# A change to a kernel

A Trainium2 kernel in raw Bass. Each change is traced through the code before it is run; then its result is given, and at the end why.

## The inputs

From the reference program:

~~~python
kernel_name = 'mk_gps_d1_gnn_r8_de25e9'
~~~

The reference program's inputs, by name, type and shape:

~~~text
x: float32 [2500, 256]
src: int32 [80000]
dst: int32 [80000]
L0_gnn_W_l: float32 [256, 256]
L0_gnn_W_r: float32 [256, 256]
L0_gnn_att: float32 [4, 64]
L0_gnn_bias: float32 [256]
L0_gnn_gamma: float32 [256]
L0_gnn_beta: float32 [256]
L0_mix_W_qk: float32 [2, 256, 256]
L0_mix_b_qk: float32 [2, 256]
L0_mix_W_v: float32 [256, 256]
L0_mix_b_v: float32 [256]
L0_mix_gamma: float32 [256]
L0_mix_beta: float32 [256]
L0_ffn_gate_w: float32 [256, 8]
L0_ffn_gate_b: float32 [8]
L0_ffn_w1: float32 [8, 256, 1024]
L0_ffn_b1: float32 [8, 1024]
L0_ffn_w2: float32 [8, 1024, 256]
L0_ffn_b2: float32 [8, 256]
~~~

## The kernel

This version passes the check below. Parts that the changes do not touch are left out, as marked.

~~~python
from contextlib import ExitStack
import concourse.bass as bass
from concourse import mybir
F32 = mybir.dt.float32
BF16 = mybir.dt.bfloat16
I32 = mybir.dt.int32
I16 = mybir.dt.int16
U32 = mybir.dt.uint32
ALU = mybir.AluOpType
ACT = mybir.ActivationFunctionType
AX = mybir.AxisListType
P = 128
NODES, DIM = 2500, 256
HEADS, HEAD = 4, 64
EDGES = 80000
TILES = -(-NODES // P)
# ... lines 17 to 20 left out
PASSES = -(-NODES // SPAN)
SUBS = GROUPS + PASSES
G = 4
QUADS = SUBS // G
RUN = 8
SUBS_RUN = RUN * G
RUNS = QUADS // RUN
RING = 2 * RUN
TURNS = QUADS // RING
CHUNKS = -(-SUBS // P)
SUBS_PAD = CHUNKS * P
QUAD_EDGES = G * P
ROW = DIM + HEADS
ROW3 = 3 * DIM
# ... lines 35 to 39 left out
assert GROUPS * P == EDGES and QUADS * G == SUBS and RUNS * RUN == QUADS and TURNS * RING == QUADS
BIG = 1e30
EXPERTS, FF = 8, 1024
CAP = -(-5 * NODES // (4 * EXPERTS))
FCH = FF // P
CT = -(-CAP // 4)
CTS = [CT, CT, CT, CAP - 3 * CT]
# ... lines 47 to 53 stand in the diff
def settle(eng, m):
    eng.sem_inc(m.met, 1)
class Chain:
    def __init__(self, eng, sem, base):
        self.eng, self.sem, self.base, self.n = eng, sem, base, 0
    def step(self, ins, settled=None):
# ... lines 60 to 62 left out
        if settled:
            settle(self.eng, settled)
# ... lines 65 to 68 left out
def sem_set(nc, ctx, prefix, names):
    sems = {}
    for name in names.split():
        if name[-1] == "*":
            sems[name[:-1]] = [semaphore(nc, ctx, f"{prefix}_{name[:-1]}{i}") for i in range(2)]
        else:
            sems[name] = semaphore(nc, ctx, f"{prefix}_{name}")
    return sems
def semaphore(nc, ctx, name):
    if isinstance(ctx, list):
        ctx.append(nc.alloc_semaphore(name=name))
        return ctx[-1]
    return ctx.enter_context(nc.semaphore(name))
# ... lines 82 to 85 left out
def memory(nc, ctx):
    m = Memory()
    def sb(name, shape, dt=F32):
        return ctx.enter_context(nc.sbuf_tensor(name, shape, dt))
    def dram(name, shape, dt=F32):
        return nc.dram_tensor(name, shape, dt, kind="Internal").ap()
# ... lines 92 to 107 left out
    m.links = sb("links", [1, 4, SUBS_PAD], BF16)
    m.keep = sb("keep_cols", [P, QUADS])
    m.final = sb("final_rows", [P, TILES], I32)
    m.bank = [ctx.enter_context(nc.psum_tensor(f"bank{i}", [P, 512], F32)) for i in range(8)]
# ... lines 112 to 116 left out
    m.constants = ctx.enter_context(nc.semaphore("constants"))
    m.prepared = ctx.enter_context(nc.semaphore("prepared"))
    m.weights_in = [ctx.enter_context(nc.semaphore(f"weights_in{q}")) for q in range(2)]
    m.met = ctx.enter_context(nc.semaphore("met"))
    m.loaded = [ctx.enter_context(nc.semaphore(f"att_loaded{r}")) for r in range(4)]
    m.gathered = [ctx.enter_context(nc.semaphore(f"att_gathered{r}")) for r in range(RING)]
    m.shifted = ctx.enter_context(nc.semaphore("lam_shifted"))
    m.d_xl = dram("d_xl", (PAD, ROW))
    m.d_xr = dram("d_xr", (PAD, ROW3), BF16)
# ... lines 126 to 132 stand in the diff
        return ctx.enter_context(nc.sbuf_tensor(name, shape, dt))
# ... lines 134 to 141 stand in the diff
    m.key_max = sb("lambda_key_max", [P, DIM])[:, :]
    m.drow = sb("e_drow", [P, 4, QUAD_EDGES], BF16)
    m.xr = sb("e_xr", [P, 4, ROW3], BF16)
    m.used = [0, 0]
def ring_view(m, half, partitions, *shape, dt=F32):
# ... lines 147 to 149 left out
    at = m.used[half]
    m.used[half] += n
    assert m.used[half] <= EARLY * G * ROW
    flat = m.ring[:, half * EARLY * G:(half + 1) * EARLY * G, :].rearrange("p n c -> p (n c)")
    view = flat[0:partitions, at:at + n]
# ... lines 155 to 162 stand in the diff
    m.w1 = sb("w1_rows", [P, 2, 2, FF])
    m.w2 = sb("w2_rows", [P, 2, FCH, DIM])
    m.b1 = sb("b1_cols", [P, 2, FCH])
    m.b2 = sb("b2_cols", [P, 2, 2])
def rstd_pool(pool, out, var, halves):
    return pool.tensor_tensor(out, var, halves, ALU.pow)
def survey(nc, ctx, m, a):
    sb = lambda name, shape, dt=F32: ctx.enter_context(nc.sbuf_tensor(name, shape, dt))
    s = sem_set(nc, m.front, "sur", "ends att blank ones ident tri ids iotas later zeros half var rstd xn aug chain "
# ... lines 172 to 180 stand in the diff
    eids = sb("p_eids", [P, EXPERTS], I32)
    att_raw = sb("p_att_raw", [P, DIM])
    att_lin = sb("p_att_lin", [P, DIM])
    wa = sb("p_wa", [P, 2, DIM])
# ... lines 185 to 201 left out
    passed = sb("n_passed", [PASSES, 2, SUBS_PAD], BF16)
# ... lines 203 to 230 left out
    links = sb("n_links", [P, 4, CHUNKS])
    links_t = sb("n_links_t", [4 * CHUNKS, P], BF16)
# ... lines 233 to 238 left out
    st = sb("a_st", [P, 2, 4, 6])
    mv = sb("a_mv", [P, TILES, 2])
    ve = sb("a_ve", [P, TILES])
    rs = sb("a_rs", [P, TILES])
# ... lines 243 to 249 stand in the diff
    ps_rk = [m.bank[0], m.bank[1], m.bank[2], m.bank[3]]
    ps_ends = [m.bank[4], m.bank[5]]
    ps_turn = [m.bank[4], m.bank[5]]
    ps_walk = m.bank[6][:, 256:256 + 3 * CHUNKS].rearrange("p (c k) -> p c k", k=3)
# ... lines 254 to 262 left out
    def by_sub(column):
        return column.unsqueeze(2).to_broadcast([P, CHUNKS, P])
    with nc.Block() as block:
        @block.sync
        def _(sp):
# ... lines 268 to 282 left out
            sp.wait_ge(s["blank"], 1)
# ... lines 284 to 286 left out
            for h in range(2):
                for i, vec in ((3, a.b_qk[1, :]), (0, a.mix_gamma), (1, a.mix_beta), (2, a.b_qk[0, :])):
                    sp.dma_start(m.cols[:, h, i:i + 1], vec[h * P:h * P + P].unsqueeze(1)).then_inc(m.constants, 16)
            sp.dma_start(m.bk_row[:, :], a.b_qk[1, :].unsqueeze(0)).then_inc(m.constants, 16)
            sp.dma_start(m.bv[:, :], a.b_v.partition_broadcast(P)).then_inc(m.constants, 16)
            for t, vec in ((m.bias, a.bias), (m.gamma, a.gamma), (m.beta, a.beta)):
                sp.dma_start(t[:, :], vec.partition_broadcast(P)).then_inc(m.constants, 16)
            for h in range(2):
                sp.dma_start(m.gate_w[:, h, :], a.gate_w[h * P:h * P + P, :]).then_inc(m.constants, 16)
# ... lines 296 to 315 stand in the diff
                if n == 14:
                    sp.wait_ge(s["tables"], 2)
                    sp.dma_start(m.d_rows.rearrange("(c p) e -> p c e", p=P), rows[:, :, :]).then_inc(s["stored"], 16)
            sp.wait_ge(s["tables"], 3)
            sp.dma_start(m.links[0:1, :, :].rearrange("o k (c p) -> o (k c) p", p=P), links_t[:, :]).then_inc(s["stored"], 16)
            sp.wait_ge(s["base"], 1)
            for r in range(4):
                sp.wait_ge(stored_r[r], 16)
            sp.wait_ge(s["stored"], 32)
            settle(sp, m)
            for k in range(4):
# ... lines 327 to 337 stand in the diff
                cols = slice(4 * b, 4 * b + 4)
                pool.wait_ge(s["var"], b + 1)
                rstd_pool(pool, rs[:, cols], ve[:, cols], neghalf[:, :]).then_inc(s["rstd"], 1)
            def edges_of(table, out, chunks, landed):
                for c in chunks:
                    pool.indirect_dma_start(out[:, c, :], None, table.rearrange("(g e) -> g e", e=P),
                                            bass.IndirectOffsetOnAxis(ap=row_of[:, c:c + 1], axis=0)).then_inc(landed, 16)
            def first_rows():
                pool.wait_ge(s["taken"], 2)
                for r in range(4):
                    pool.wait_ge(stored_l[r], 16 * FOURS)
                settle(pool, m)
                for i in range(EARLY * G):
                    pool.indirect_dma_start(m.ring[:, i, :], None, m.d_xl, bass.IndirectOffsetOnAxis(
                        ap=m.idx[:, i:i + 1], axis=0)).then_inc(m.gathered[i // G], 16)
            pool.memset(m.ones[:, :], 1.0).then_inc(s["ones"], 1)
            pool.memset(m.ident[:, :], 0.0).then_inc(s["ones"], 1)
            pool.memset(m.x[:, TILES - 1, :], 0.0).then_inc(s["blank"], 1)
# ... lines 356 to 369 left out
            pool.memset(m.keep[:, :], 1.0).then_inc(s["zeros"], 1)
# ... lines 371 to 375 left out
            pool.memset(held[:, :, :], 0.0).then_inc(s["zeros"], 1)
            pool.memset(join[:, :], 0.0).then_inc(s["zeros"], 1)
            roots(1)
            pool.wait_ge(s["places"], 1)
            edges_of(a.src, src_i, range(0, 3), s["fetched"])
            roots(2)
            edges_of(a.src, src_i, range(3, CHUNKS), s["fetched"])
            edges_of(a.dst, dst_i, range(0, 2), s["gathered"])
            roots(3)
            edges_of(a.dst, dst_i, range(2, CHUNKS), s["gathered"])
            roots(4)
# ... lines 387 to 393 stand in the diff
            ch = Chain(dve, s["chain"], 0)
            def variances(b):
                tiles = range(4 * b, 4 * b + 4)
                dve.wait_ge(fill[b], 16 if b < FOURS - 1 else 32)
                for n in tiles:
                    dve.bn_stats(st[:, b % 2, n % 4, :], m.x[:, n, :]).then_inc(s["norm"], 1)
                for n in tiles:
                    dve.wait_ge(s["norm"], 8 * b + n % 4 + 1)
                    dve.bn_aggr(mv[:, n, :], st[:, b % 2, n % 4, :]).then_inc(s["norm"], 1)
                dve.wait_ge(s["norm"], 8 * b + 8)
                dve.tensor_scalar(ve[:, 4 * b:4 * b + 4], mv[:, 4 * b:4 * b + 4, 1], LN_EPS, None, ALU.add).then_inc(s["var"], 1)
            def normals(b):
                dve.wait_ge(s["rstd"], b + 1)
                for n in range(4 * b, 4 * b + 4):
                    dve.tensor_scalar(m.xn[:, n, 0:DIM], m.x[:, n, :], mv[:, n, 0:1], rs[:, n:n + 1],
                                      ALU.subtract, ALU.mult).then_inc(s["xn"], 1)
            def remainder(n):
# ... lines 411 to 420 stand in the diff
                dve.wait_ge(s["keys"], n + 1)
                if n == 0:
                    dve.tensor_copy(m.key_max[:, :], m.keys[:, 0, :]).then_inc(s["peak"], 1)
# ... lines 424 to 426 left out
            def passes():
                dve.wait_ge(s["iotas"], 3)
                dve.tensor_copy(number[:, :], number_i[:, :]).then_inc(s["chain"], 1)
                dve.tensor_scalar(limit[:, :], number_i[:, :], float(SPAN), None, ALU.mult).then_inc(s["chain"], 1)
                dve.tensor_scalar(hit[:, :, :], turn_i[:, :, :], 0.0, None, ALU.is_equal).then_inc(s["chain"], 1)
                dve.tensor_copy(m.lane[:, :], ids[:, 0:1, 0]).then_inc(s["chain"], 1)
                dve.wait_ge(s["ends"], 16)
                dve.tensor_copy(ends[:, :], ends_i[:, :]).then_inc(s["chain"], 1)
                dve.wait_ge(s["chain"], 4)
                dve.tensor_reduce(turn[:, :], hit[:, :, :], AX.X, ALU.add).then_inc(s["chain"], 1)
                dve.tensor_scalar(quadrant[:, :], m.lane[:, :], float(SPAN), None, ALU.is_ge).then_inc(s["chain"], 1)
                dve.wait_ge(s["chain"], 7)
                dve.tensor_copy(lanes[:, :, :], turn[:, :].unsqueeze(2).to_broadcast([PASSES, G, SPAN])).then_inc(s["chain"], 1)
                dve.tensor_copy(pair[:, 1:2], turn[:, 0:1]).then_inc(s["pair"], 1)
                ch.n = 8
            def score_weights():
                dve.wait_ge(s["att"], 16)
                dve.tensor_scalar(att_lin[:, :], att_raw[:, :], 0.2, None, ALU.mult).then_inc(s["scaled"], 1)
                dve.wait_ge(weights[0], 32)
                dve.wait_ge(s["scaled"], 1)
                for h in range(2):
                    dve.tensor_tensor(wa[:, h, :], w_l[:, h, 0:DIM], att_lin[:, :], ALU.mult).then_inc(s["wa"], 1)
                for h in range(2):
                    dve.wait_ge(s["wa"], h + 1)
                    dve.tensor_reduce(w_l[:, h, DIM:ROW], wa[:, h, :].rearrange("p (h c) -> p h c", h=HEADS), AX.X, ALU.add).then_inc(s["aug"], 1)
            def first_subs():
                dve.wait_ge(s["endsps"], 1)
# ... lines 454 to 463 left out
                dve.tensor_scalar(passed[:, 0, :], sub_i[:, :], first_at[:, 0:1], None, ALU.is_ge).then_inc(s["passed"], 1)
                dve.tensor_scalar(passed[:, 1, :], quad_i[:, :], first_at[:, 0:1], None, ALU.is_ge).then_inc(s["passed"], 1)
            def places():
                dve.wait_ge(s["walkps"], 1)
# ... lines 468 to 470 left out
                dve.tensor_scalar(row_of[:, :], place[:, :], float(GROUPS - 1), None, ALU.min).then_inc(s["places"], 1)
            def held_lanes():
                dve.wait_ge(s["walkps"], 2)
                dve.tensor_scalar(m.base[:, :], ps_base, float(LAST_BASE), None, ALU.min).then_inc(s["base"], 1)
                ch.step(dve.tensor_copy(held_at[:, :], ps_held))
                dve.wait_ge(s["zeros"], 1)
                dve.tensor_tensor(m.keep[:, 1:QUADS], held_at[:, 1:QUADS], held_at[:, 0:QUADS - 1], ALU.is_equal)
                ch.step(dve.tensor_scalar(upto[:, :], tile_i[:, :], quadrant[:, 0:1], None, ALU.add))
            def count_quads(b):
                for n in range(4 * b, 4 * b + 4):
                    if n >= 4:
                        dve.wait_ge(s["wa"], 2 + n - 3)
                    dve.tensor_scalar(junk2[:, n % 4, :], held_at[:, :], upto[:, n:n + 1], 0.0, ALU.is_le, ALU.add,
                                      accum_out=times[:, n:n + 1]).then_inc(s["wa"], 1)
            def final_rows():
                dve.tensor_scalar(own[:, :], m.lane[:, 0:1].to_broadcast([P, TILES]), float(-P), None, ALU.add).then_inc(s["wa"], 1)
                dve.wait_ge(s["wa"], 2 + TILES + 1)
                dve.scalar_tensor_tensor(out=m.final[:, :], in0=times[:, :], scalar=float(P), in1=own[:, :],
                                         op0=ALU.mult, op1=ALU.add)
                dve.tensor_scalar(start[:, 0, :], walk[:, 0, :], float(SPAN), None, ALU.mult).then_inc(s["chain"], 1)
                dve.tensor_scalar(start[:, 1, :], walk[:, 2, :], float(LAST_BASE), float(SPAN), ALU.min, ALU.mult).then_inc(s["chain"], 1)
                dve.tensor_scalar(start[:, 2, :], walk[:, 1, :], float(-P), 1.0, ALU.mult, ALU.add).then_inc(s["chain"], 1)
                ch.n += 3
            def fixed_rows():
# ... lines 495 to 498 left out
                dve.tensor_copy(m.tile_ids[:, :, :], ids[:, :, :]).then_inc(s["fixed"], 1)
                dve.tensor_scalar(up[:, :], diag_i[:, :], 1.0, None, ALU.is_equal).then_inc(s["shifts"], 1)
                dve.tensor_scalar(up_first[:, :], diag_i[:, :], float(1 - P), None, ALU.is_equal).then_inc(s["shifts"], 1)
                dve.tensor_scalar(down[:, :], diag_i[:, :], -1.0, None, ALU.is_equal).then_inc(s["shifts"], 1)
                dve.tensor_scalar(down_last[:, :], diag_i[:, :], float(P - 1), None, ALU.is_equal).then_inc(s["shifts"], 1)
                dve.tensor_scalar(inner[:, :], end_i[:, :], 0.0, None, ALU.not_equal).then_inc(s["fixed"], 1)
                dve.wait_ge(s["fixed"], 2)
                dve.tensor_reduce(inner1[:, :], inner[:, :], AX.X, ALU.min).then_inc(s["fixed"], 1)
# ... lines 507 to 512 left out
                dve.tensor_copy(held[:, 0, 1:CHUNKS + 1], dst[:, :, P - 1]).then_inc(s["links"], 1)
                dve.tensor_copy(held[:, 1, 1:CHUNKS + 1], walk[:, 0, :]).then_inc(s["links"], 1)
            def source_rows():
                dve.wait_ge(s["fetched"], 16 * CHUNKS)
                dve.tensor_copy(src[:, :, :], src_i[:, :, :]).then_inc(s["turned"], 1)
            def span_offsets():
                dve.tensor_tensor(rel[:, :, :], dst[:, :, :], by_sub(start[:, 0, :]), ALU.subtract).then_inc(s["chain"], 1)
                dve.tensor_tensor(cyc[:, :, :], dst[:, :, :], by_sub(start[:, 2, :]), ALU.add).then_inc(s["chain"], 1)
# ... lines 521 to 529 left out
                dve.tensor_tensor(cyc[:, :, :], cyc[:, :, :], inside[:, :, :], ALU.mult).then_inc(s["turned"], 1)
                dve.tensor_tensor(rel[:, :, :], dst[:, :, :], by_sub(start[:, 1, :]), ALU.subtract).then_inc(s["chain"], 1)
# ... lines 532 to 534 left out
                dve.tensor_scalar(rel16[:, :, :], rel[:, :, :], -1.0, float(P), ALU.max, ALU.min).then_inc(s["tables"], 1)
                dve.wait_ge(s["zeros"], 4)
                dve.tensor_tensor(rows[:, :, 1:P], dst[:, :, 1:P], dst[:, :, 0:P - 1], ALU.not_equal).then_inc(s["chain"], 1)
# ... lines 538 to 540 left out
                dve.tensor_tensor(single[:, :], dst[:, :, 0], dst[:, :, P - 1], ALU.is_equal).then_inc(s["chain"], 1)
                dve.tensor_tensor(same[:, 0, :], ps_shift[:, 0, :], dst[:, :, 0], ALU.is_equal).then_inc(s["chain"], 1)
                dve.tensor_tensor(same[:, 1, :], ps_shift[:, 1, :], walk[:, 0, :], ALU.is_equal).then_inc(s["chain"], 1)
                ch.n += 3
                dve.wait_ge(s["chain"], ch.n)
                dve.tensor_tensor(join[:, 0:CHUNKS], same[:, 0, :], same[:, 1, :], ALU.mult).then_inc(s["links"], 1)
                dve.tensor_scalar(rows[:, :, 1:P], rows[:, :, 1:P], -BIG, None, ALU.mult).then_inc(s["chain"], 1)
# ... lines 548 to 556 left out
                dve.tensor_copy(m.idx[:, 0:half], ps_turn[0][:, :]).then_inc(s["taken"], 1)
                dve.tensor_copy(m.idx[:, half:SUBS_PAD], ps_turn[1][:, 0:SUBS_PAD - half]).then_inc(s["taken"], 1)
# ... lines 559 to 562 left out
                dve.tensor_tensor(links[:, 0, :], single[:, :], join[:, 0:CHUNKS], ALU.mult).then_inc(s["chain"], 1)
                dve.tensor_copy(links[:, 1, :], join[:, 0:CHUNKS]).then_inc(s["chain"], 1)
                ch.n += 2
                ch.step(dve.tensor_scalar(goes_on[:, :], ps_next, inner1[:, 0:1], None, ALU.mult))
                dve.tensor_tensor(links[:, 2, :], single[:, :], goes_on[:, :], ALU.mult).then_inc(s["chain"], 1)
                dve.tensor_copy(links[:, 3, :], goes_on[:, :]).then_inc(s["chain"], 1)
                ch.n += 2
                dve.wait_ge(s["chain"], ch.n)
                dve.tensor_scalar(links[:, :, :], links[:, :, :], -1.0, BIG, ALU.add, ALU.mult).then_inc(s["links"], 1)
# ... lines 572 to 576 left out
                dve.tensor_copy(links_t[:, :], ps_links).then_inc(s["tables"], 1)
# ... lines 578 to 639 left out
        def _(pe):
# ... lines 641 to 656 left out
            def shifts():
# ... lines 658 to 668 left out
            def turn_lanes():
                pe.wait_ge(s["turned"], 2)
                pe.wait_ge(s["taken"], 2)
                for c in range(CHUNKS):
                    last = pe.transpose(ps_turn[c // 4][:, c % 4 * P:c % 4 * P + P], cyc[:, c, :], m.ident[:, :])
                last.then_inc(s["turnps"], 1)
            def next_joins():
                pe.wait_ge(s["links"], 3)
                pe.matmul(ps_next, down[:, :], join[:, 0:CHUNKS], start=True, stop=False)
                pe.matmul(ps_next, down_last[:, :], join[:, 1:CHUNKS + 1], start=False, stop=True).then_inc(s["shiftps"], 1)
            def turn_links():
                pe.wait_ge(s["links"], 4)
                pe.transpose(ps_links, links[:, :, :].rearrange("p k c -> p (k c)"), m.ident[:, :]).then_inc(s["linksps"], 1)
# ... lines 682 to 695 left out
            def right_product(n):
# ... lines 697 to 699 left out
                if n >= 4:
                    pe.wait_ge(s["rest"], n - 3)
# ... lines 702 to 732 left out
            for n in range(TILES):
                right_product(n)
                if n == 6:
                    shifts()
# ... lines 737 to 744 left out
        def _(act):
            def rows_turned(n):
                act.wait_ge(s["xtps"], n + 1)
                act.copy(m.xnt[:, n, :], ps_x[n % 2][:, 0:DIM]).then_inc(s["xt"], 1)
# ... lines 749 to 760 stand in the diff
                    act.wait_ge(stored_l[n % 4], n // 4 * 16)
                act.copy(xl[:, n % 4, :], ps_l[n % 2][:, 0:ROW]).then_inc(s["xl"], 1)
                act.wait_ge(s["xl"], n + 1)
                settle(act, m)
# ... lines 765 to 776 left out
WEIGH_LAG = RUN + 3
CLOSE_LAG = WEIGH_LAG + 1
SPREAD_LAG = WEIGH_LAG - 1
STORE_LAG = CLOSE_LAG + 4
SHARED = QUADS - WEIGH_LAG
class Quad:
    def __init__(self, turn, slot):
        self.turn, self.slot = turn + slot // RING, slot % RING
        self.k = self.turn * RING + self.slot
        self.at = self.slot % RUN
        self.run = self.turn * 2 + self.slot // RUN
    def ago(self, n):
        return Quad(self.turn, self.slot - n)
    def of(self, n):
        return self.turn * (RING // n) + self.slot // n
    def known(self):
        return isinstance(self.k, int)
    def since(self, first):
        return not self.known() or self.k >= first
    def exists(self):
        return not self.known() or 0 <= self.k < QUADS
def over_quads(eng, body, behind=0):
    for slot in range(RING):
        body(Quad(0, slot))
    with eng.Fori(1, TURNS - 1) as turn:
        for slot in range(RING):
            body(Quad(turn, slot))
    for slot in range(RING + behind):
        body(Quad(TURNS - 1, slot))
# ... lines 806 to 812 stand in the diff
    xl = m.ring
    drow, xr = m.drow, m.xr
    sel = sb("e_sel", [P, 2, QUAD_EDGES], BF16)
    edge = sb("e_edge", [P, 2, G, DIM])
# ... lines 817 to 838 left out
    lam = sb("l_lam", [P, 2, DIM])
# ... lines 840 to 851 left out
    FOURS = TILES // 4
# ... lines 853 to 866 left out
    with nc.Block() as block:
        @block.sync
        def _(sp):
            def load(q):
                r = q.slot % 4
                if q.since(4):
                    sp.wait_ge(s["sel"], q.k - 3)
                    sp.wait_ge(s["edges"], q.k - 3)
                    settle(sp, m)
                base = sp.value_load(m.base[0:1, bass.ds(q.k, 1)], min_val=0, max_val=LAST_BASE)
                sp.dma_start(drow[:, r, :], m.d_rel[bass.ds(q.k * G, G), :].rearrange("g e -> (g e)").partition_broadcast(P)).then_inc(loaded[r], 16)
                sp.dma_start(xr[:, r, :], m.d_xr[bass.ds(base * SPAN, P), :]).then_inc(loaded[r], 16)
            def load_rows(q):
                p = q.slot // RUN
                if q.since(2 * RUN):
                    sp.wait_ge(s["tops"], q.run - 1)
                    settle(sp, m)
                subs = bass.ds(q.run * SUBS_RUN, SUBS_RUN)
                sp.dma_start(rows[:, p, :], m.d_rows[subs, :].unsqueeze(0).to_broadcast([HEADS, SUBS_RUN, ROWS])).then_inc(s["rows"][p], 16)
            def store(q):
                r = q.slot % 4
                sp.wait_ge(s["acc"], q.k + 1)
                settle(sp, m)
                sp.dma_start(m.d_hist[bass.ds(q.k * P, P), :], flat(acc[:, r, :, :])).then_inc(stored[r], 16)
            def reload(b):
                tiles = slice(4 * b, min(4 * b + 4, TILES - 1))
                if b == 0:
                    sp.wait_ge(sl["ctxps"], 1)
# ... lines 895 to 911 stand in the diff
        def _(pool):
            def quad(q):
                p = q.slot // RUN
                if q.at == 0 and not q.known():
                    pool.wait_ge(s["idx"], q.run - 1)
                if q.known() and q.k < EARLY:
                    return
                if q.since(RING):
                    pool.wait_ge(s["prod"], q.k - RING + 1)
                settle(pool, m)
                for g in range(G):
                    at = q.at * G + g
                    column = m.idx[:, q.k * G + g:q.k * G + g + 1] if q.known() else idx[p][:, at:at + 1]
                    pool.indirect_dma_start(xl[:, q.slot * G + g, :], None, m.d_xl, bass.IndirectOffsetOnAxis(
                        ap=column, axis=0)).then_inc(gathered[q.slot], 16)
                if q.known() and q.k == RING - 1:
                    pool.wait_ge(sl["var"], 2)
                    rstd_pool(pool, rs[:, :], ve[:, :], neghalf[:, :]).then_inc(sl["rstd"], 1)
            over_quads(pool, quad)
            pool.wait_ge(sl["mix"], 2)
            pool.tensor_tensor(m.b_mix[:, :], m.b_mix[:, :], m.beta[:, :], ALU.add).then_inc(sl["rowed"], 1)
            pool.wait_ge(sl["rowed"], 1)
            pool.wait_ge(sl["x"], 16 * (FOURS + 1))
            for b in range(FOURS):
                four = m.x[:, 4 * b:4 * b + 4, :]
                pool.tensor_tensor(four, four, m.b_mix[:, :].unsqueeze(1).to_broadcast([P, 4, DIM]), ALU.add)
        @block.vector
        def _(dve):
            dve.tensor_copy(att_relu, m.att_relu[:, :]).then_inc(s["fixed"], 1)
            dve.tensor_copy(lane_up, m.lane_up[:, :]).then_inc(s["fixed"], 1)
# ... lines 942 to 945 left out
            dve.memset(neghalf[:, :], -0.5).then_inc(sl["var"], 1)
            dve.wait_ge(s["init"], 4)
            dve.wait_ge(s["fixed"], 2)
            lamed = Chain(dve, sl["chain"], 0)
            def keys_less(b):
# ... lines 951 to 953 left out
                less = dve.tensor_tensor(keys, keys, ps_shift.unsqueeze(1).to_broadcast([P, 4, DIM]), ALU.add)
                if b < FOURS - 1:
                    less.then_inc(sl["less"], 1)
                else:
                    lamed.step(less)
                    dve.tensor_scalar(m.keys[:, TILES - 1, :], m.keys[:, TILES - 1, :], 0.0, None, ALU.min).then_inc(sl["less"], 1)
            def lambda_rows():
# ... lines 961 to 966 stand in the diff
                    lamed.step(dve.bn_stats(st[:, half, :], lam[:, half, :]), settled=m)
                    lamed.step(dve.bn_aggr(mv[:, half, :], st[:, half, :]))
                dve.tensor_scalar(ve[:, :], mv[:, :, 1], LN_EPS, None, ALU.add).then_inc(sl["var"], 1)
            def lambda_normal():
                dve.wait_ge(sl["rstd"], 1)
                lamed.step(dve.tensor_tensor(sc[:, :], rs[:, :], m.cols[:, :, 0], ALU.mult))
                for half in range(2):
                    lamed.step(dve.tensor_scalar(lam[:, half, :], lam[:, half, :], mv[:, half, 0:1], sc[:, half:half + 1],
                                                 ALU.subtract, ALU.mult))
                    dve.tensor_scalar(lam[:, half, :], lam[:, half, :], m.cols[:, half, 1:2], None, ALU.add).then_inc(sl["bn"], 1)
            def select(q):
                r, b = q.slot % 4, q.slot % 2
                dve.wait_ge(loaded[r], (q.of(4) + 1) * 32)
                if q.since(2):
                    dve.wait_ge(s["edges"], q.k - 1)
                dve.tensor_scalar(sel[:, b, :], drow[:, r, :], m.lane[:, 0:1], None, ALU.is_equal).then_inc(s["sel"], 1)
            def sum_edges(q):
                b = q.slot % 2
                dve.wait_ge(s["edges"], q.k + 1)
                dve.wait_ge(gathered[q.slot], (q.turn + 1) * 64)
                if q.since(2):
# ... lines 988 to 1004 left out
            def spread(q):
                b = q.slot % 2
                if q.since(2):
                    dve.wait_ge(s["agg"], q.k - 1)
                dve.tensor_tensor(selt[:, b, :, :], lane_up.unsqueeze(1).to_broadcast([P, G, P]),
                                  m.cyclic[:, bass.ds(q.k * G, G)].unsqueeze(2).to_broadcast([P, G, P]),
                                  ALU.is_equal).then_inc(s["selt"], 1)
            def add_sums(q):
# ... lines 1013 to 1019 left out
                if q.since(4):
                    dve.wait_ge(stored[r], q.of(4) * 16)
                dve.scalar_tensor_tensor(out=flat(acc[:, r, :, :]), in0=flat(before), scalar=m.keep[:, bass.ds(q.k, 1)],
                                         in1=ps_agg[q.slot % 2], op0=ALU.mult, op1=ALU.add).then_inc(s["acc"], 1)
            def share_weights(q):
                b = q.slot % 2
                dve.wait_ge(s["ex"], q.k + 1)
                dve.tensor_tensor(prod[:, b, 2:4, :, 0:HEAD], xl[:, q.slot * G + 2:q.slot * G + 4, 0:DIM].rearrange("p g (h c) -> p g h c", h=HEADS),
                                  prod[:, b, 2:4, :, HEAD:HCOLS].to_broadcast([P, 2, HEADS, HEAD]), ALU.mult).then_inc(s["shares"], 1)
            def linear(o):
                p = o.slot // RUN
                dve.wait_ge(s["score"], o.k + RUN)
                dve.tensor_tensor(score[:, p, :, :], score[:, p, :, :],
                                  xl[:, p * SUBS_RUN:(p + 1) * SUBS_RUN, DIM:ROW].rearrange("p i h -> p h i"), ALU.add).then_inc(s["lin"], 1)
            def scan_on(o):
                p = o.slot // RUN
                dve.wait_ge(s["turned"], o.run + 1)
                dve.wait_ge(s["rows"][p], (o.turn + 1) * 16)
                dve.tensor_tensor_scan(run[:, :], rows[:, p, 0:P], ps_turn, -BIG, ALU.add, ALU.max).then_inc(s["run"], 1)
            def scan_back(o):
                p = o.slot // RUN
                dve.wait_ge(s["run"], o.run + 1)
                dve.tensor_tensor_scan(top[:, back], rows[:, p, 1:PEN][:, back], run[:, back], -BIG, ALU.add, ALU.max).then_inc(s["top"], 1)
            def take_ends(o):
                p = o.slot // RUN
                dve.wait_ge(s["ends"], o.run + 1)
                dve.tensor_copy(heads[:, :, 1:SUBS_RUN + 1], ps_ends[:, 0:P].rearrange("p (h i) -> p h i", h=HEADS)).then_inc(s["heads"], 1)
                dve.tensor_copy(heads[:, :, 0:1], fwd[:, 1 - p, :, SUBS_RUN:SUBS_RUN + 1]).then_inc(s["heads"], 1)
            def chain_on(o):
                p = o.slot // RUN
                dve.wait_ge(s["heads"], 2 * o.run + 2)
                dve.wait_ge(s["links"], 2 * o.run + 2)
                dve.tensor_tensor_scan(flat(fwd[:, p, :, :]), flat(fwd_link[:, :, :]), flat(heads[:, :, :]), -BIG,
                                       ALU.add, ALU.max).then_inc(s["fwd"], 1)
                dve.tensor_tensor_scan(bwd[:, 0:P][:, back], flat(bwd_link[:, :, :])[:, back], ps_ends[:, P:2 * P][:, back], -BIG,
                                       ALU.add, ALU.max).then_inc(s["bwd"], 1)
# ... lines 1056 to 1061 left out
            def first_gap(o):
                dve.wait_ge(s["carried"], 2 * o.run + 2)
                dve.tensor_tensor(drop[:, :], carried[:, 0, :, 0], bwd[:, 0:P:SUBS_RUN], ALU.subtract).then_inc(s["drop"], 1)
# ... lines 1065 to 1074 left out
            def raise_more(o):
                p = o.slot // RUN
# ... lines 1077 to 1079 left out
            def less_tops(o):
                p = o.slot // RUN
                dve.wait_ge(s["topped"], o.run + 1)
                dve.tensor_tensor(flat(diff[:, p, :, :]), flat(score[:, p, :, :]), ps_turn, ALU.subtract).then_inc(s["diff"], 1)
# ... lines 1084 to 1086 left out
            def rescale(o):
                dve.wait_ge(s["fac"], o.run + 1)
                if o.since(1):
                    dve.wait_ge(s["acc"], o.k)
                dve.scalar_tensor_tensor(out=old[:, :, :], in0=ps_fac.unsqueeze(2).to_broadcast([P, HEADS, HCOLS]), scalar=1.0,
                                         in1=acc[:, 3, :, :], op0=ALU.add, op1=ALU.mult).then_inc(s["old"], 1)
            def quad(q):
                live = q.exists()
                o = q.ago(RUN + q.at)
                closing = o.exists() and q.since(RUN)
# ... lines 1097 to 1110 stand in the diff
                    select(q.ago(-2))
                if at == 2:
# ... lines 1113 to 1134 stand in the diff
                if at == 2:
# ... lines 1136 to 1141 stand in the diff
                    lambda_rows()
                if q.known() and q.k == CLOSE_LAG:
                    lambda_normal()
            for k in range(2):
# ... lines 1146 to 1148 left out
        def _(pe):
            def contexts(b):
# ... lines 1151 to 1154 left out
                if b == FOURS - 1:
                    last.then_inc(sl["ctxps"], 1)
            def query_weights():
                pe.wait_ge(sl["less"], FOURS)
                for half in range(2):
                    for inn in range(2):
                        last = pe.transpose(ps_wide[:, half * DIM + inn * P:half * DIM + inn * P + P],
                                            m.w_q[:, inn, half * P:half * P + P], m.ident[:, :])
                last.then_inc(sl["wqps"], 1)
            def turn_contexts():
                pe.wait_ge(sl["ctx"], 2)
                pe.wait_ge(sl["wq"], 1)
# ... lines 1167 to 1170 left out
                last.then_inc(sl["turnedps"], 1)
            def lambda_rows():
                pe.wait_ge(sl["turned"], 1)
# ... lines 1174 to 1177 left out
                last.then_inc(sl["lamps"], 1)
            def mix_weights():
                pe.wait_ge(sl["bn"], 2)
# ... lines 1181 to 1185 left out
                last.then_inc(sl["mixps"], 1)
            def mix_row():
                pe.wait_ge(sl["mix"], 1)
                for half in range(2):
                    last = pe.matmul(ps_wide[:, 0:DIM], m.cols[:, half, 2:3].to_broadcast([P, P]), lam[:, half, :], start=(half == 0), stop=(half == 1))
                last.then_inc(sl["mixps"], 1)
            def edges(q):
                r, b = q.slot % 4, q.slot % 2
                pe.wait_ge(loaded[r], (q.of(4) + 1) * 32)
# ... lines 1195 to 1198 left out
                for g in (2, 3, 0, 1):
# ... lines 1200 to 1203 left out
                    if g < 2:
                        if g == 0:
                            pe.wait_ge(gathered[q.slot], (q.turn + 1) * 64)
                        last = pe.matmul(out, m.ident[:, :], xl[:, q.slot * G + g, 0:DIM], start=False, stop=True)
                last.then_inc(s["edges"], 1)
            def turn_scores(o):
# ... lines 1210 to 1214 left out
                if o.known() and o.k == 0:
                    pe.wait_ge(sl["turned"], 1)
                pe.transpose(ps_turn, flat(score[:, p, :, :]), m.ident[:, :]).then_inc(s["turned"], 1)
            def take_ends(o):
                pe.wait_ge(s["top"], o.run + 1)
                if o.since(RUN):
                    pe.wait_ge(s["old"], o.run)
                pe.transpose(ps_ends[:, 0:P], top[:, P - 1:P], m.ident[:, :])
                pe.transpose(ps_ends[:, P:2 * P], top[:, 0:1], m.ident[:, :]).then_inc(s["ends"], 1)
# ... lines 1224 to 1251 left out
            def quad(q):
                o = q.ago(RUN + q.at)
                at = q.at if o.exists() and q.since(RUN) else None
# ... lines 1255 to 1286 left out
        def _(act):
# ... lines 1288 to 1308 left out
            def links(o):
# ... lines 1310 to 1343 left out
def node_update(nc, ctx, m, a):
    sb = lambda name, shape, dt=F32: ctx.enter_context(nc.sbuf_tensor(name, shape, dt))
    s = sem_set(nc, m.sems, "upd", "init row den share out neg_part low_e mixps hid joined stats1 aggr1 var1 rstd1 turned x1 stats2 aggr2 var2 rstd2 shift norm normps normt logits gex gexed oh posps gate_chain packed placed kept scattered")
    fetched = [m.sems.enter_context(nc.semaphore(f"upd_fetched{b}")) for b in range(TILES // 4)]
    bias, gamma, gate_w, gate_b = m.bias, m.gamma, m.gate_w, m.gate_b
    FOURS = TILES // 4
# ... lines 1350 to 1372 left out
    which = sb("u_which", [P, TILES])
    hot = sb("u_hot", [P, TILES, EXPERTS])
    before = sb("u_before", [P, TILES + 1, EXPERTS])
# ... lines 1376 to 1378 left out
    at = sb("u_at", [P, TILES])
# ... lines 1380 to 1388 left out
    def mix(n):
        return ps_mix[n // 4 % 2][n % 4 // 2][:, n % 2 * DIM:n % 2 * DIM + DIM]
    with nc.Block() as block:
# ... lines 1392 to 1474 left out
        def _(dve):
# ... lines 1476 to 1505 left out
            def places(b):
# ... lines 1507 to 1569 left out
            def shifts(b):
# ... lines 1571 to 1641 left out
def experts(nc, ctx, m, a):
    sb = lambda name, shape, dt=F32: ctx.enter_context(nc.sbuf_tensor(name, shape, dt))
# ... lines 1644 to 1659 left out
    with nc.Block() as block:
        @block.sync
        def _(sp):
            def load_rows(e):
                if e >= 4:
                    sp.wait_ge(s["out"], (e - 3) * 2)
                for j in range(4):
                    lo = e * CAP + j * CT
# ... lines 1668 to 1742 left out
        def _(act):
            def keep_rows(e):
                for half in range(2):
                    act.wait_ge(s["rowst"], e * 2 + 1 + half)
                    act.copy(rowst[:, e % 2, half, :], m.bank[half][:, 0:CAP]).then_inc(s["rowsb"], 1)
# ... lines 1748 to 1762 left out
        def _(dve):
            def tokens(e):
                q = e % 2
                dve.wait_ge(landed[e % 4], (e // 4 + 1) * 64)
                if e >= 2:
                    dve.wait_ge(s["stored"][q], e // 2 * 64)
# ... lines 1769 to 1773 left out
            def results(e, i):
# ... lines 1775 to 1779 left out
                dve.tensor_tensor(one, m.bank[6 + i][0:CT, :].rearrange("p (j c) -> p j c", j=2),
                                  rows[e % 4][0:CT, two, DIM + 1:DIM + 2].to_broadcast([CT, 2, DIM]), ALU.mult).then_inc(s["shared"], 1)
# ... lines 1782 to 1792 left out
                if e >= 2:
                    dve.wait_ge(s["stored"][q], e // 2 * 64)
                dve.tensor_tensor(out[0:CT, q, two, :], one, rows[e % 4][0:CT, two, HEAD_COLS:PACK], ALU.add).then_inc(s["out"], 1)
            dve.wait_ge(s["blank"], 4)
# ... lines 1797 to 1806 left out
def graph_block(nc, x, src, dst, W_l, W_r, att, bias, gamma, beta, W_qk, b_qk, W_v, b_v, mix_gamma, mix_beta,
# ... lines 1808 to 1812 left out
    a.gate_w, a.gate_b, a.w1, a.b1, a.w2, a.b2 = gate_w, gate_b, w1, b1, w2, b2
    with ExitStack() as whole:
        m = memory(nc, whole)
        m.sems = whole
# ... lines 1817 to 1823 stand in the diff
            nc.all_engine_barrier()
            with ExitStack() as buffers:
                attend(nc, buffers, m, a)
        with ExitStack() as back:
            back_memory(nc, back, m)
            for stage in (node_update, experts):
                with ExitStack() as buffers:
                    stage(nc, buffers, m, a)
def kernel(**inputs):
# ... lines 1833 to 1838 left out
    for name in _INS:
        a = _np.ascontiguousarray(inputs[name])
        arrays[f"in_{name}_dram"] = a
        args.append(nc.dram_tensor(f"in_{name}_dram", a.shape, _mybir.dt.from_np(a.dtype), kind="ExternalInput").ap())
    args.append(nc.dram_tensor("out_0_dram", (NODES, DIM), F32, kind="ExternalOutput").ap())
# ... lines 1844 to 1846 left out
~~~

## The check

Each version is built for the chip and then run in the instruction-level simulator with its race detector on. The run must end, and the outputs must be finite and agree with the reference within bounds. A version can fail by a data race, a semaphore race, a deadlock, NaN or inf, wrong values, a read of memory that it has not written, or a refusal by the build. The simulator fills memory that was never written with NaN and refuses most reads of bytes that still belong to an earlier tile.

## Change 1, to the kernel above

~~~diff
--- before.py
+++ after.py
@@ -47,7 +47,8 @@
 TRASH = EXPERTS * CAP
 HEAD_COLS = DIM + 4
 PACK = HEAD_COLS + DIM
-ZERO_ROWS = 4
+BLANKS = 2 * (TURNS - 2)
+BLANK = -(-(TRASH + 1) // (2 * BLANKS)) * 2
 EARLY = RING // 2
 LN_EPS = 1e-5
 CONSTANTS = 20 * 16
@@ -126,7 +127,7 @@
     m.d_rel = dram("d_rel", (SUBS_PAD, P), BF16)
     m.d_rows = dram("d_rows", (SUBS_PAD, ROWS))
     m.d_hist = dram("d_hist", (QUADS * P, ACC))
-    m.d_in = dram("d_in", (TRASH + ZERO_ROWS, PACK))
+    m.d_in = dram("d_in", (BLANK * BLANKS, PACK))
     return m
 def shared_memory(nc, ctx, m):
     def sb(name, shape, dt=F32):
@@ -134,8 +135,10 @@
     m.ring = sb("gathered_rows", [P, RING * G, ROW])
     m.cols = sb("lambda_cols", [P, 2, 4])
     m.keys = m.x
-    m.w_q = sb("lambda_w_q", [P, 2, DIM])[:, :, :]
-    m.w_v = sb("lambda_w_v", [P, 2, DIM])[:, :, :]
+    lambda_w = sb("lambda_w", [P, 4, DIM])
+    m.w_q = lambda_w[:, 0:2, :]
+    m.w_v = lambda_w[:, 2:4, :]
+    m.blank = lambda_w[:, :, :].rearrange("p k d -> p (k d)")[0:BLANK // 2, 0:PACK]
     m.ctxt = sb("lambda_ctxt", [P, 2, DIM + 1])[:, :, :]
     m.bv = sb("lambda_bv", [P, DIM])[:, :]
     m.bk_row = sb("lambda_bk_row", [1, DIM])[:, :]
@@ -155,8 +158,6 @@
     if dt == I32:
         view = view.bitcast(I32)
     return view if len(shape) == 1 else view.rearrange("p (a b) -> p a b", a=shape[0])
-def front_memory(nc, ctx, m):
-    m.zero = ctx.enter_context(nc.sbuf_tensor("zero", [P, ZERO_ROWS, PACK], F32))
 def back_memory(nc, ctx, m):
     def sb(name, shape, dt=F32):
         return ctx.enter_context(nc.sbuf_tensor(name, shape, dt))
@@ -169,12 +170,13 @@
 def survey(nc, ctx, m, a):
     sb = lambda name, shape, dt=F32: ctx.enter_context(nc.sbuf_tensor(name, shape, dt))
     s = sem_set(nc, m.front, "sur", "ends att blank ones ident tri ids iotas later zeros half var rstd xn aug chain "
-                "wa scaled norm fixed endsps passed walkps places shifts gathered fetched links shiftps turned turnps taken linksps tables stored "
+                "wa scaled norm fixed endsps passed walkps places shifts gathered fetched links shiftps turned turnps taken linksps tables stored linked "
                 "xtps xt right left hi keys rest mid xr xl peak base pair maxps peaks top topps bottom")
     FOURS = TILES // 4
+    RIGHTS = 8
     fill = [semaphore(nc, m.front, f"sur_fill{b}") for b in range(FOURS)]
     weights = [semaphore(nc, m.front, f"sur_weights{k}") for k in range(2)]
-    stored_r = [semaphore(nc, m.front, f"sur_stored_r{r}") for r in range(4)]
+    stored_r = [semaphore(nc, m.front, f"sur_stored_r{r}") for r in range(RIGHTS)]
     stored_l = [semaphore(nc, m.front, f"sur_stored_l{r}") for r in range(4)]
     lane = sb("p_lane", [P, P], I32)
     ids = sb("p_ids", [P, TILES, 2], I32)
@@ -243,7 +245,7 @@
     neghalf = sb("a_neghalf", [P, 4])
     rest = sb("a_rest", [P, 2, DIM])
     xl = sb("a_xl", [P, 4, ROW])
-    xr3 = sb("a_xr3", [P, 4, ROW3], BF16)
+    xr3 = sb("a_xr3", [P, RIGHTS, ROW3], BF16)
     mx = sb("l_mx", [P, 2])
     ps_x = [m.bank[0], m.bank[1]]
     ps_l = [m.bank[2], m.bank[3]]
@@ -296,20 +298,10 @@
                 sp.dma_start(m.w_q[:, h, :], a.W_qk[0, h * P:h * P + P, :]).then_inc(m.constants, 16)
                 sp.dma_start(m.w_v[:, h, :], a.W_v[h * P:h * P + P, :]).then_inc(m.constants, 16)
             sp.dma_start(m.gate_b[:, :], a.gate_b.partition_broadcast(P)).then_inc(m.constants, 16)
-            blank = TRASH + ZERO_ROWS
-            m.zero_stored = 16 * -(-blank // (P * ZERO_ROWS))
-            def blank_slots(lo):
-                n = min(P * ZERO_ROWS, blank - lo) // ZERO_ROWS
-                sp.dma_start(m.d_in[lo:lo + n * ZERO_ROWS, :].rearrange("(p r) c -> p r c", r=ZERO_ROWS),
-                             m.zero[0:n, :, :]).then_inc(m.prepared, 16)
             for n in range(TILES):
                 sp.wait_ge(s["xr"], n + 1)
                 settle(sp, m)
-                sp.dma_start(m.d_xr[n * P:n * P + P, :], xr3[:, n % 4, :]).then_inc(stored_r[n % 4], 16)
-                if n == 6:
-                    sp.wait_ge(s["zeros"], 5)
-                if n >= 6 and n % 2 == 0 and (n - 6) * 2 * P < blank:
-                    blank_slots((n - 6) * 2 * P)
+                sp.dma_start(m.d_xr[n * P:n * P + P, :], xr3[:, n % RIGHTS, :]).then_inc(stored_r[n % RIGHTS], 16)
                 if n == 8:
                     sp.wait_ge(s["tables"], 1)
                     sp.dma_start(m.d_rel.rearrange("(c p) e -> p c e", p=P), rel16[:, :, :]).then_inc(s["stored"], 16)
@@ -317,7 +309,7 @@
                     sp.wait_ge(s["tables"], 2)
                     sp.dma_start(m.d_rows.rearrange("(c p) e -> p c e", p=P), rows[:, :, :]).then_inc(s["stored"], 16)
             sp.wait_ge(s["tables"], 3)
-            sp.dma_start(m.links[0:1, :, :].rearrange("o k (c p) -> o (k c) p", p=P), links_t[:, :]).then_inc(s["stored"], 16)
+            sp.dma_start(m.links[0:1, :, :].rearrange("o k (c p) -> o (k c) p", p=P), links_t[:, :]).then_inc(s["linked"], 16)
             sp.wait_ge(s["base"], 1)
             for r in range(4):
                 sp.wait_ge(stored_r[r], 16)
@@ -327,11 +319,11 @@
                 base = sp.value_load(m.base[0:1, k:k + 1], min_val=0, max_val=LAST_BASE)
                 sp.dma_start(m.drow[:, k, :], m.d_rel[k * G:k * G + G, :].rearrange("g e -> (g e)").partition_broadcast(P)).then_inc(m.loaded[k], 16)
                 sp.dma_start(m.xr[:, k, :], m.d_xr[bass.ds(base * SPAN, P), :]).then_inc(m.loaded[k], 16)
+            for r in range(RIGHTS):
+                sp.wait_ge(stored_r[r], 16 * len(range(r, TILES, RIGHTS)))
             for r in range(4):
-                sp.wait_ge(stored_r[r], 16 * FOURS)
                 sp.wait_ge(stored_l[r], 16 * FOURS)
-            sp.wait_ge(s["stored"], 48)
-            sp.wait_ge(m.prepared, m.zero_stored)
+            sp.wait_ge(s["linked"], 16)
         @block.gpsimd
         def _(pool):
             def roots(b):
@@ -387,7 +379,6 @@
             pool.memset(rows[:, :, 0:PEN], 0.0).then_inc(s["zeros"], 1)
             pool.affine_select(out=m.tri[:, :], in_=m.ones[:, :], compare_op=ALU.is_ge, fill=0.0, base=0,
                                pattern=[[1, P]], channel_multiplier=-1).then_inc(s["tri"], 1)
-            pool.memset(m.zero[:, :, :], 0.0).then_inc(s["zeros"], 1)
             first_rows()
         @block.vector
         def _(dve):
@@ -411,10 +402,10 @@
                 dve.wait_ge(s["hi"], n + 1)
                 if n >= 2:
                     dve.wait_ge(s["xr"], n - 1)
-                dve.tensor_tensor(rest[:, n % 2, :], ps_rk[n % 4][:, 0:DIM], xr3[:, n % 4, 0:DIM], ALU.subtract).then_inc(s["rest"], 1)
+                dve.tensor_tensor(rest[:, n % 2, :], ps_rk[n % 4][:, 0:DIM], xr3[:, n % RIGHTS, 0:DIM], ALU.subtract).then_inc(s["rest"], 1)
             def last_part(n):
                 dve.wait_ge(s["mid"], n + 1)
-                dve.tensor_tensor(xr3[:, n % 4, 2 * DIM:3 * DIM], rest[:, n % 2, :], xr3[:, n % 4, DIM:2 * DIM],
+                dve.tensor_tensor(xr3[:, n % RIGHTS, 2 * DIM:3 * DIM], rest[:, n % 2, :], xr3[:, n % RIGHTS, DIM:2 * DIM],
                                   ALU.subtract).then_inc(s["xr"], 1)
             def peak(n):
                 valid = LAST if n == TILES - 1 else P
@@ -749,12 +740,12 @@
             def right_part(n):
                 act.wait_ge(s["right"], n + 1)
                 act.copy(m.keys[:, n, :], ps_rk[n % 4][:, DIM:2 * DIM]).then_inc(s["keys"], 1)
-                if n >= 4:
-                    act.wait_ge(stored_r[n % 4], n // 4 * 16)
-                act.copy(xr3[:, n % 4, 0:DIM], ps_rk[n % 4][:, 0:DIM]).then_inc(s["hi"], 1)
+                if n >= RIGHTS:
+                    act.wait_ge(stored_r[n % RIGHTS], n // RIGHTS * 16)
+                act.copy(xr3[:, n % RIGHTS, 0:DIM], ps_rk[n % 4][:, 0:DIM]).then_inc(s["hi"], 1)
             def middle_part(n):
                 act.wait_ge(s["rest"], n + 1)
-                act.copy(xr3[:, n % 4, DIM:2 * DIM], rest[:, n % 2, :]).then_inc(s["mid"], 1)
+                act.copy(xr3[:, n % RIGHTS, DIM:2 * DIM], rest[:, n % 2, :]).then_inc(s["mid"], 1)
             def left_part(n):
                 act.wait_ge(s["left"], n + 1)
                 if n >= 4:
@@ -806,7 +797,7 @@
 def attend(nc, ctx, m, a):
     sb = lambda name, shape, dt=F32: ctx.enter_context(nc.sbuf_tensor(name, shape, dt))
     s = sem_set(nc, m.sems, "att", "init idx sel edges summed relu score lin turned run top ends heads fwd bwd carried drop cols raised tops topped diff rr f fac ex prod selt agg old acc rows* links fixed shares")
-    sl = sem_set(nc, m.sems, "lam", "chain less e ctxps ctx wqps wq turnedps turned lamps lam var rstd bn mixps mix rowed x")
+    sl = sem_set(nc, m.sems, "lam", "chain less e ctxps ctx wqps wq turnedps turned lamps lam var rstd bn mixps mix rowed x clear")
     loaded, gathered = m.loaded, m.gathered
     stored = [m.sems.enter_context(nc.semaphore(f"att_stored{r}")) for r in range(4)]
     idx = [sb(f"e_idx{q}", [P, SUBS_RUN], I32) for q in range(2)]
@@ -895,17 +886,25 @@
                 sp.dma_start(m.x[:, tiles, :], a.x[tiles.start * P:tiles.stop * P, :].rearrange("(t p) c -> p t c", p=P)).then_inc(sl["x"], 16)
                 if b == FOURS - 1:
                     sp.dma_start(m.x[0:LAST, TILES - 1, :], a.x[(TILES - 1) * P:NODES, :]).then_inc(sl["x"], 16)
+            def blank_slots(q):
+                sp.wait_ge(sl["clear"], 1)
+                settle(sp, m)
+                sp.dma_start(m.d_in[bass.ds((q.of(RUN) - 2) * BLANK, BLANK), :].rearrange("(p r) c -> p r c", r=2),
+                             m.blank.unsqueeze(1).to_broadcast([BLANK // 2, 2, PACK])).then_inc(m.prepared, 16)
             def quad(q):
                 if q.exists():
                     if q.since(4):
                         load(q)
                     if q.at == 0:
                         load_rows(q)
+                if not q.known() and q.at == 4:
+                    blank_slots(q)
                 if q.known() and QUADS <= q.k < QUADS + FOURS:
                     reload(q.k - QUADS)
                 if q.since(STORE_LAG):
                     store(q.ago(STORE_LAG))
             over_quads(sp, quad, behind=STORE_LAG)
+            sp.wait_ge(m.prepared, 16 * BLANKS)
             for r in range(4):
                 sp.wait_ge(stored[r], 16 * (QUADS // 4))
         @block.gpsimd
@@ -961,6 +960,7 @@
                 dve.wait_ge(sl["ctx"], 2)
                 lamed.step(dve.reciprocal(rz[:, :], ctxt[:, :, DIM]))
                 dve.wait_ge(sl["lamps"], 1)
+                dve.memset(m.blank, 0.0).then_inc(sl["clear"], 1)
                 for half in range(2):
                     lamed.step(dve.scalar_tensor_tensor(out=lam[:, half, :], in0=ps_lam[:, half * DIM:half * DIM + DIM],
                                                         scalar=rz[:, half:half + 1], in1=m.bv, op0=ALU.mult, op1=ALU.add))
@@ -1097,14 +1097,10 @@
                 at = q.at if closing else None
                 if at == 0:
                     linear(o)
-                if at == 1:
-                    take_ends(o)
                 if at == 3:
                     factor(o)
                 if live:
                     sum_edges(q)
-                if at == 1:
-                    chain_on(o)
                 if at == 2:
                     raise_tops(o)
                 if not q.known() or q.k + 2 < QUADS:
@@ -1113,22 +1109,22 @@
                     raise_more(o)
                 if live:
                     relus(q)
-                if at == 0:
-                    scan_on(o)
                 if at == 1:
+                    take_ends(o)
+                    chain_on(o)
                     carry(o)
                 if at == 4:
                     rescale(o)
                 v = q.ago(WEIGH_LAG)
                 if v.known() and SHARED <= v.k < QUADS:
                     share_weights(v)
+                w = q.ago(SPREAD_LAG)
+                if at == 4 and q.since(SPREAD_LAG) and w.exists():
+                    spread(w)
                 if q.since(CLOSE_LAG):
                     add_sums(q.ago(CLOSE_LAG))
-                w = q.ago(SPREAD_LAG)
-                if q.since(SPREAD_LAG) and w.exists():
+                if at != 4 and q.since(SPREAD_LAG) and w.exists():
                     spread(w)
-                if at == 0:
-                    scan_back(o)
                 if at == 1:
                     first_gap(o)
                     first_drop(o)
@@ -1136,6 +1132,9 @@
                     less_tops(o)
                 if live:
                     scores(q)
+                if at == 0:
+                    scan_on(o)
+                    scan_back(o)
                 if q.known() and q.k < FOURS:
                     keys_less(q.k)
                 if q.known() and q.k == RUN:
@@ -1817,7 +1816,6 @@
         with ExitStack() as front:
             shared_memory(nc, front, m)
             with ExitStack() as buffers:
-                front_memory(nc, buffers, m)
                 m.front = []
                 survey(nc, buffers, m, a)
             nc.clear_and_free_semaphores(m.front)
~~~

### Trace

1. The hunks, in order.
   - Constants: ZERO_ROWS goes; BLANKS and BLANK arrive.
   - `m.d_in` takes shape (BLANK * BLANKS, PACK).
   - `lambda_w` [P, 4, DIM] holds `m.w_q`, `m.w_v` and the alias `m.blank`.
   - `front_memory` and `m.zero` go.
   - Survey gains semaphore `linked`; RIGHTS = 8; `stored_r` has 8 entries; `xr3` has 8 slots.
   - SP of survey: blank stores removed, links store on `linked`, final waits rewritten.
   - Pool: memset of `m.zero` removed, with its `zeros` increment.
   - DVE and ACT: `xr3` indices modulo RIGHTS.
   - Attend: semaphore `clear`, `blank_slots`, wait on `m.prepared`, memset of `m.blank`.
   - DVE `quad`: take_ends, chain_on, scan_on, scan_back and spread move.
   - `front_memory` call removed.

2. Sizes. TILES = 20, FOURS = 5, GROUPS = 625. SPAN is left out; the asserts need SUBS to be a multiple of 64, and SPAN = 32 gives PASSES = 79, SUBS = 704, QUADS = 176, TURNS = 11, which fits. Then BLANKS = 18, CAP = 391, TRASH = 3128, BLANK = ceil(3129/36) * 2 = 174. 174 * 18 = 3132 rows, equal to the old TRASH + 4. `m.blank` is partitions 0..86, columns 0..515 of 1024: all of `w_q` and four columns of `w_v` on those partitions. In general the formula covers at least TRASH + 1 rows.

3. Do the loop stores cover every row of `d_in`? `if not q.known() and q.at == 4` holds only inside `Fori(1, TURNS - 1)`, turns 1..9, at slots 4 and 12. `q.of(RUN) - 2` is turn*2 + slot//8 - 2: first trip 0 and 1, turn 5 gives 8 and 9, turn 9 gives 16 and 17. Last rows are 17*174 = 2958 to 3131. The destination view is [87, 2, 516] and the source, a broadcast of [87, 516], matches. A DMA source may repeat elements. Eighteen stores add 288, and `sp.wait_ge(m.prepared, 16 * BLANKS)` needs all 288, so no partial count can satisfy it. Covered.

4. Who fills `m.blank` before it is read? `dve.memset(m.blank, 0.0).then_inc(sl["clear"], 1)` runs in lambda_rows, in the first turn at k = 8; SP first waits `clear` at turn 1, slot 4. The memset itself needs `lamps`, from PE work that is not behind any blank store. SP has by then issued the whole first turn of loads, so the new wait does not starve DVE.

5. Does the memset overwrite live `w_q` or `w_v`? `query_weights` transposes `m.w_q` to PSUM; `turn_contexts` waits `wq`, and `lambda_rows` on PE waits `turned` before ending in `lamps`. The Trainium skill's TensorE page says matmuls start and complete in program order, so `lamps` follows the transposes too. The copy that raises `wq` and the operands of mix_weights are left out; printed mix_row uses `m.cols` and `lam` only. Multiplying by W_v belongs to the product that yields `ps_lam`, which DVE scales by `rz` and adds `bv`; that is finished at `lamps`. The printed lines show no later reader. No later write is printed either, and the stores are all awaited before the `front` stack is released.

6. `xr3` with eight slots. ACT for n = 8 waits `stored_r[0] >= 16`, and for n = 16 waits 32; n = 7 waits nothing and has a fresh slot. DVE writes slot n % 8 only after `mid`, and SP stores after `xr`. All indices of hi, middle, remainder, last part and store use RIGHTS. `ps_rk[n % 4]` and `rest[n % 2]` keep their old guards. Final waits: r = 0..3 get tiles r, r+8, r+16, hence 48; r = 4..7 get 32. These equal the increments.

7. The unchanged middle wait, `for r in range(4): sp.wait_ge(stored_r[r], 16)`: is it now too weak? It still shows tiles 0..3 landed, since a slot's second store follows its first through ACT's wait. ACT's waits for n = 12..19 also cover tiles 4..11, reached through `xr`. The early loads k = 0..3 read 128 rows from `base * SPAN`. Four quads are at most 2048 edges, about 64 nodes at 32 edges each, so the base lies in the lowest rows. Rows 0..511, and indeed 0..1535, have landed. It holds.

8. `stored` and `linked`. Rel and rows add 32 to `stored`, and the wait for 32 now needs exactly those two. The links store is awaited as `linked >= 16` at the end of survey, before attend. On `zeros`, the removed memset was the last increment; printed waits are 1 and 4, and the rows memset is before it. The wait for 5 went with the hunk. The removed `m.prepared` wait is replaced at the end of attend, before node_update. Whether left-out lines name `m.zero_stored` is not shown.

9. Space. Survey loses 4*516*4 = 8256 bytes and gains 4*768*2 = 6144 per partition; the net is smaller. `lambda_w` equals the old pair. Persistent semaphores grow by one; survey's five extras are freed. The change raises no stage's SBUF use.

10. DVE, at == 0. Scans move behind `scores(q)`. Could PE, waiting on `top`, hold something scores needs? scan_back already stood after sum_edges, relus and add_sums, so edges(q) and agg(q-12) were already required before `top`. The additional requirement is relu of q, which follows from the sums of q. scores writes the current run's half of `score`, while o uses the other. scan_back still waits `run`. Some ACT and PE quad lines are left out, but no printed line closes a cycle.

11. DVE, at == 1. take_ends and chain_on go behind relus. PE's take_ends needs `top`, issued at at == 0 in the preceding quad, so `ends` can still arrive whether edges(q) stands before or after it. sum_edges and relus do not read `fwd`, `bwd` or `heads` in printed code. chain_on waits `heads` 2*run+2 and `links`; carry stays after it and first_gap waits `carried`. The order take_ends, chain_on, carry, first_gap is retained.

12. Spread at at == 4. spread(q-10) waits `agg >= q-11`; add_sums(q-12) needs agg of the same quad, q-12. Swapping adds no requirement. `at == 4` and `at != 4` are exclusive, and None takes the later branch, so each quad is spread once. rescale still precedes add_sums at run start.

13. Operand check: memset of an SBUF view starting at partition 0 with 87 partitions is a legal DVE write; the store is an ordinary SP DMA, fp32 both sides.

14. The riskiest new access is the memset over `w_q` and `w_v`; it is closed by `dve.wait_ge(sl["lamps"], 1)` just before it. The second concern, the moved scans and chain, shows no cycle. No fault follows from the printed lines, so the forecast is a pass, with the remaining doubt in unprinted PE and ACT orders.

Verdict before the run: it passes the check (chance of passing: 82 in 100).

### Result

The version passed the check. It also gave the right result on a Trainium2 chip.

## Why change 1 passed

A near version failed with a semaphore race:

~~~text
SemaphoreRace: SP (I-159) waits for semaphore $160 sur_stored >= 32, which can be met by SP (I-135) (incremented it to 32) and also by SP (I-152) (incremented it to 48): on hardware the wait may pass after either.
~~~

From that version to this one:

~~~diff
--- before.py
+++ after.py
@@ -171,5 +171,5 @@
     sb = lambda name, shape, dt=F32: ctx.enter_context(nc.sbuf_tensor(name, shape, dt))
     s = sem_set(nc, m.front, "sur", "ends att blank ones ident tri ids iotas later zeros half var rstd xn aug chain "
-                "wa scaled norm fixed endsps passed walkps places shifts gathered fetched links shiftps turned turnps taken linksps tables stored "
+                "wa scaled norm fixed endsps passed walkps places shifts gathered fetched links shiftps turned turnps taken linksps tables stored linked "
                 "xtps xt right left hi keys rest mid xr xl peak base pair maxps peaks top topps bottom")
     FOURS = TILES // 4
@@ -310,5 +310,5 @@
                     sp.dma_start(m.d_rows.rearrange("(c p) e -> p c e", p=P), rows[:, :, :]).then_inc(s["stored"], 16)
             sp.wait_ge(s["tables"], 3)
-            sp.dma_start(m.links[0:1, :, :].rearrange("o k (c p) -> o (k c) p", p=P), links_t[:, :]).then_inc(s["stored"], 16)
+            sp.dma_start(m.links[0:1, :, :].rearrange("o k (c p) -> o (k c) p", p=P), links_t[:, :]).then_inc(s["linked"], 16)
             sp.wait_ge(s["base"], 1)
             for r in range(4):
@@ -324,5 +324,5 @@
             for r in range(4):
                 sp.wait_ge(stored_l[r], 16 * FOURS)
-            sp.wait_ge(s["stored"], 48)
+            sp.wait_ge(s["linked"], 16)
         @block.gpsimd
         def _(pool):
~~~

The change could most easily have broken at survey's middle wait, `sp.wait_ge(s["stored"], 32)`. It must mean that the `d_rel` and `d_rows` stores have landed before SP loads `m.drow` from `m.d_rel`. The links store is issued before that wait.

In the near version the links store also raised `stored`. Three DMAs of 16 then stood ahead of a wait for 32. The kernel above has the same three and passes: with four `xr3` slots ACT's wait for n = 19 is for the store of tile 15, which SP issues after the `d_rows` store, while with eight slots it is for tile 11 only; that this lost order exposed the race is an inference. The message shows it: `sur_stored >= 32` "can be met by SP (I-135) (incremented it to 32) and also by SP (I-152) (incremented it to 48)". I-152 is the links store: it is the last of the three that SP issues on `stored`, and it brings the count to 48. The DMA page gives the rule: completion is not FIFO per issuing engine, and DMAs in flight on one semaphore can fill a count before an earlier one has landed. So 32 could be reached with part of `d_rows` still outstanding.

The passing version sends the links store to `s["linked"]`. `stored` receives only 16 + 16, so 32 is its full total, and the closing `sp.wait_ge(s["linked"], 16)` covers the links row.

The other large risk, the memset of `m.blank` over the lambda weights, stands behind `dve.wait_ge(sl["lamps"], 1)`.

The trace in hindsight. Step 8 decided it: "the wait for 32 now needs exactly those two". It counted correctly but did not say that a third 16 on that semaphore would be a race.



Step 2 rested on a guess: SPAN = 32 is not printed, though the assert `QUADS * G == SUBS` and the RING multiple fit it. Step 7 rested on an average, 80000 / 2500 = 32 edges per node. Steps 5, 10 and 11 rested on left-out PE and ACT lines: the readers of `w_q` and `w_v`, and the PE order around the moved scans. The pass settles, for the simulator, that no race or deadlock comes from those places, and the right result on a Trainium2 chip agrees.

To carry over. When a wait on a DMA semaphore asks for less than the total already issued on it, check every DMA issued before that wait: a later transfer on the same semaphore can meet the count, unless it has a semaphore of its own or is issued only after the earlier ones are known to have landed.
